# A change to a kernel

A Trainium2 kernel in Tile. Each change is traced through the code before it is run; then its result is given, and at the end why.

## The inputs

From the reference program:

~~~python
kernel_name = 'mk_metaformer_d2_conv_nchw96_1d9c43'
~~~

The reference program's inputs, by name, type and shape:

~~~text
x: float32 [2, 96, 96, 96]
L0_conv_in_proj_w: float32 [384, 96]
L0_conv_off1_w: float32 [192, 192, 3, 3]
L0_conv_off1_b: float32 [192]
L0_conv_bn_gamma: float32 [192]
L0_conv_bn_beta: float32 [192]
L0_conv_bn_mean: float32 [192]
L0_conv_bn_var: float32 [192]
L0_conv_off2_w: float32 [2, 192, 1, 1]
L0_conv_x_proj_weight: float32 [4, 38, 192]
L0_conv_dt_projs_weight: float32 [4, 192, 6]
L0_conv_dt_projs_bias: float32 [4, 192]
L0_conv_A_logs: float32 [768, 16]
L0_conv_Ds: float32 [768]
L0_conv_ln_gamma: float32 [192]
L0_conv_ln_beta: float32 [192]
L0_conv_out_proj_w: float32 [96, 192]
L0_ffn_W1: float32 [384, 96]
L0_ffn_b1: float32 [384]
L0_ffn_W2: float32 [96, 384]
L0_ffn_b2: float32 [96]
L1_conv_kv_w: float32 [192, 96]
L1_conv_q_w: float32 [96, 96]
L1_conv_lepe_w: float32 [96, 1, 5, 5]
L1_conv_lepe_b: float32 [96]
L1_conv_proj_w: float32 [96, 96]
L1_conv_proj_b: float32 [96]
L1_ffn_W1: float32 [384, 96]
L1_ffn_b1: float32 [384]
L1_ffn_W2: float32 [96, 384]
L1_ffn_b2: float32 [96]
~~~

## The kernel

This version passes the check below. Parts that the changes do not touch are left out, as marked.

~~~python
from contextlib import ExitStack
import concourse.bass as bass
import concourse.tile as tile
from concourse import mybir
from concourse.masks import make_identity
from concourse._compat import with_exitstack
F32 = mybir.dt.float32
HP = mybir.dt.float16
BF = mybir.dt.bfloat16
F8 = mybir.dt.float8e5
AF = mybir.ActivationFunctionType
ALU = mybir.AluOpType
AX = mybir.AxisListType
PSUM = bass.MemoryType.PSUM
DRAM = bass.MemoryType.DRAM
NB = 2
C = 96
HW = 96
NTOK = HW * HW
WIN = 6
NW = HW // WIN
SEQ = WIN * WIN
T = WIN * HW
# ... lines 24 to 31 stand in the diff
HD = 32
CELLS = HW // 2
NCELL = CELLS * CELLS
EPS_LNC = 1e-6
# ... lines 36 to 65 stand in the diff
            nc.tensor.matmul(
# ... lines 67 to 77 stand in the diff
            nc.tensor.matmul(
                py[:C, c, :H2],
                w.w2[:, m, :],
                h8[:, m, c * H2 : (c + 1) * H2],
                start=(m == 0),
                stop=(m == NM - 1),
# ... lines 84 to 91 stand in the diff
    def quantized(src, shape, name, keep8):
        f = tmp.tile(shape, F32, tag=name, name=pre + name)
        nc.sync.dma_start(f, src)
        q = (const if keep8 else tmp).tile(shape, F8, tag=pre + name + "q", name=pre + name + "q")
        nc.vector.tensor_copy(q, f, saturate=False)
        if keep8:
            return q
        g = const.tile(shape, F32, tag=pre + name + "g", name=pre + name + "g")
        nc.vector.tensor_copy(g, q)
        return g
    w.w1 = quantized(W1t, [C, HID], "w1", True)
    w.w2 = quantized(W2t, [128, NM, C], "w2", True)
# ... lines 104 to 110 stand in the diff
        nc.sync.dma_start(t, a[name])
        return t
    k.w_in = load("in_proj", [C, 4 * C])
    k.w_c1 = load("off1", [C, 2, 9, 2 * C])
    k.w_out = load("out_proj", [C, 2, C])
    k.dt_b = load("dt_b", [C, KG, 2])
    k.ln_g = load("ln_g", [C, 2])
    k.ln_b = load("ln_b", [C, 2])
    bnv = tmp.tile([C, 5, 2], F32, tag="bnv", name="bnv")
    nc.sync.dma_start(bnv, a["bn"])
    k.bn_s = cp.tile([C, 2], F32, tag="bn_s", name="bn_s")
    k.bn_t = cp.tile([C, 2], F32, tag="bn_t", name="bn_t")
    nc.scalar.activation(k.bn_s, bnv[:, 4, :], AF.Sqrt, bias=k.eps5[:C])
    nc.vector.reciprocal(k.bn_s, k.bn_s)
    nc.vector.tensor_tensor(k.bn_s, k.bn_s, bnv[:, 1, :], ALU.mult)
    nc.vector.tensor_tensor(k.bn_t, bnv[:, 0, :], bnv[:, 3, :], ALU.subtract)
    nc.vector.tensor_tensor(k.bn_t, k.bn_t, k.bn_s, ALU.mult)
    nc.vector.tensor_tensor(k.bn_t, k.bn_t, bnv[:, 2, :], ALU.add)
    off2 = tmp.tile([C, 4], F32, tag="off2", name="off2")
    nc.sync.dma_start(off2, a["off2"])
    k.w_off = cp.tile([C, 4, C], F32, tag="w_off", name="w_off")
    nc.vector.tensor_copy(k.w_off, off2.unsqueeze(2).to_broadcast([C, 4, C]))
    xp = tmp.tile([C, 2, KG, 6 + 2 * NS], F32, tag="xp", name="xp")
    nc.sync.dma_start(xp, a["x_proj"])
    k.w_dl = cp.tile([C, 2, 2, C], F32, tag="w_dl", name="w_dl")
# ... lines 136 to 189 stand in the diff
            nc.tensor.matmul(
                pi[:C, c, : 4 * HW],
                k.w_in[:, half * C : (half + 1) * C],
                xn[:, 4 * c : 4 * c + 4, :],
# ... lines 194 to 204 stand in the diff
        for c in range(2):
            nc.tensor.matmul(
                pz[:C, c, :H2],
                k.w_in[:, (2 + half) * C : (3 + half) * C],
                xn[:, 1 + 3 * c : 4 + 3 * c, :],
# ... lines 210 to 221 stand in the diff
        for ih in range(2):
            for tap in range(9):
                dy, dx = tap // 3, tap % 3
                for c in range(2):
                    nc.tensor.matmul(
                        pc[:C, c, :H2],
                        k.w_c1[:, ih, tap, oh * C : (oh + 1) * C],
                        xin[:, ih, 3 * c + dy : 3 * c + dy + 3, dx : dx + HW],
                        start=(n == 0),
# ... lines 231 to 244 stand in the diff
            for c in range(2):
                nc.tensor.matmul(
                    po[:C, c, :H2],
                    k.w_off[:, 2 * half + yx, :],
                    t[:, half, c * H2 : (c + 1) * H2],
# ... lines 250 to 302 stand in the diff
                    nc.tensor.matmul(
                        pt[:C, c, :H2],
                        k.w_dt[:, kg, half * C : (half + 1) * C],
                        xd[:, c, :],
# ... lines 307 to 408 stand in the diff
                )
            else:
                for c in range(2):
                    rows = yv[:, c].rearrange("p (w i j) -> p w i j", i=WIN, j=WIN)
                    nc.vector.tensor_tensor(
                        rows,
                        rows,
# ... lines 416 to 513 stand in the diff
        pool = lambda name, bufs, **kw: at.enter_context(tc.tile_pool(name=name, bufs=bufs, **kw))
        big = pool("att", 1)
        wk = pool("attw", 3)
        ps = pool("ps_s", 2, space=PSUM)
        pa = pool("ps_a", 2, space=PSUM)
# ... lines 519 to 521 left out
        for n0 in range(0, nblk, 12):
            pv = ps.tile([128, 3, 512], F32, tag="s", name="pv")
            for n in range(12):
                nc.tensor.matmul(
                    pv[:, n // 4, (n % 4) * C : (n % 4 + 1) * C],
                    xn[:, (n0 + n) * 128 : (n0 + n + 1) * 128],
# ... lines 528 to 537 left out
        for n0 in range(0, NTOK, 1536):
            pk = ps.tile([128, 3, 512], F32, tag="s", name="pk")
            for i in range(3):
                nc.tensor.matmul(
                    pk[:C, i, :], W.k, xn[:, n0 + i * 512 : n0 + (i + 1) * 512], start=True, stop=True
                )
            nc.scalar.copy(kH[:, n0 : n0 + 1536], pk[:C].rearrange("p i n -> p (i n)"))
# ... lines 545 to 560 left out
        for m in range(NCELL // 128):
            m18 = wk.tile([128, HEADS, NTOK // 512], F32, tag="m18", name="m18")
            for g in range(NTOK // 512):
                pm = ps.tile([128, 3, 512], F32, tag="s", name="pm")
                for hd in range(HEADS):
                    hs = slice(hd * HD, (hd + 1) * HD)
# ... lines 567 to 577 left out
        pt = pa.tile([128, 512], F32, tag="a", name="pt")
# ... lines 579 to 593 left out
        for mc in range(6):
# ... lines 595 to 597 left out
            for n in range(nblk):
# ... lines 599 to 607 left out
                for hd in range(HEADS):
                    hs = slice(hd * HD, (hd + 1) * HD)
# ... lines 610 to 626 left out
            for hd, row, lo, hi, i in parts:
# ... lines 628 to 630 left out
                pb = ps.tile([128, 3, 512], F32, tag="s", name="pb")
# ... lines 632 to 640 left out
                r0 = 1 + 8 * mc + lo // CELLS
# ... lines 642 to 647 left out
def _l1_rows(k, P, W, ffn, xn, xs, dist, x2, out, q):
    nc = k.nc
    R = 2 * WIN
    i0 = q * WIN
    rows = xn.rearrange("p (i r w) -> p i r w", r=2, w=HW)[:, i0 : i0 + WIN]
# ... lines 653 to 675 left out
    nc.scalar.activation(p9, p9, AF.Exp, scale=C**-0.5)
# ... lines 677 to 683 left out
    for g in range(4):
        lo, hi = max(y0 + 4 * g, 0), min(y0 + 4 * g + 4, HW)
# ... lines 686 to 695 left out
    for t in range(25):
        di, dj = t // 5, t % 5
        src = vch[:, di : di + R, dj : dj + HW]
# ... lines 699 to 705 left out
    for r in range(2):
        for t in range(9):
            di, dj = t // 3, t % 3
            pb = P.ps.tile(k.pshape, F32, tag="p", name="pb2")
            for i in range(WIN):
                nc.tensor.matmul(
                    pb[:C, i // 3, (i % 3) * HW : (i % 3 + 1) * HW],
                    p9[:, r * WIN + i, t : t + 1].to_broadcast([HW, C]),
                    k.ident[:HW, :HW],
# ... lines 715 to 717 left out
            ft = P.wk.tile([C, WIN, HW], F32, tag="ft", name="ft", bufs=3)
            for c in range(2):
                a0 = i0 + di + 3 * c
                nc.vector.tensor_tensor(
                    ft[:, 3 * c : 3 * c + 3].rearrange("p i (w s) -> p i w s", s=2),
                    pb[:C, c, :H2].rearrange("p (i w s) -> p i w s", i=3, s=2),
                    dist[:, a0 : a0 + 3, dj : dj + CELLS]
                    .unsqueeze(3)
                    .to_broadcast([C, 3, CELLS, 2]),
                    ALU.mult,
                )
            nc.gpsimd.tensor_tensor(accr[:, :, r], accr[:, :, r], ft, ALU.add)
    xr = P.wk.tile([C, 2 * T], F32, tag="xr", name="xr", bufs=2)
    nc.sync.dma_start(xr, x2[:, q * 2 * T : (q + 1) * 2 * T])
    af = acc.rearrange("p r w -> p (r w)")
    for c2 in range(2):
        pp = P.ps.tile(k.pshape, F32, tag="p", name="pp2")
        for c in range(2):
            n0 = c2 * T + c * H2
            nc.tensor.matmul(pp[:C, c, :H2], W.p, af[:, n0 : n0 + H2], start=True, stop=True)
        x3 = P.wk.tile([C, T], F32, tag="x3", name="x3", bufs=2)
        nc.vector.scalar_tensor_tensor(
            x3.rearrange("p (c n) -> p c n", c=2),
            pp[:C, :, :H2],
            W.pb,
            xr[:, c2 * T : (c2 + 1) * T].rearrange("p (c n) -> p c n", c=2),
            ALU.add,
# ... lines 745 to 751 stand in the diff
    nc = k.nc
    with ExitStack() as st:
        pool = lambda name, bufs, **kw: st.enter_context(tc.tile_pool(name=name, bufs=bufs, **kw))
        cp = pool("l1c", 1)
        W = Ctx()
        def load(name, shape):
            t = cp.tile(shape, F32, tag=name, name=name)
# ... lines 759 to 762 left out
        W.pb, W.lb, W.lw = load("proj_b", [C, 1]), load("lepe_b", [C, 1]), load("lepe_w", [C, 25])
        with tc.tile_pool(name="l1t", bufs=1) as tmp:
            ffn = _ffn_weights(k, cp, tmp, "f1", a["W1_1"], a["b1_1"], a["W2_1"], a["b2_1"])
        img = pool("img", 1)
        for b in range(NB):
            xn = img.tile([C, NTOK], F32, tag="xn", name="xn")
            xs = img.tile([C, CELLS + 2, CELLS + 2], F32, tag="xs", name="xs")
            dist = img.tile([C, CELLS + 2, CELLS + 2], F32, tag="dist", name="dist")
            nc.gpsimd.memset(xs, 0.0)
            nc.gpsimd.memset(dist, 0.0)
            with ExitStack() as ns:
                npool = ns.enter_context(tc.tile_pool(name="nrm", bufs=2))
                nps = ns.enter_context(tc.tile_pool(name="ps_n", bufs=3, space=PSUM))
                k.pshape = [128, 2, 512]
                for s in range(NW):
                    xt = npool.tile([C, 2, H2], F32, tag="xt", name="xt1")
                    nc.sync.dma_start(
# ... lines 780 to 786 stand in the diff
                    cells = xs[:, 1 + 3 * s : 4 + 3 * s, 1 : CELLS + 1]
                    nc.vector.tensor_tensor(cells, hs[:, 0:6:2], hs[:, 1:6:2], ALU.add)
                    nc.vector.tensor_scalar(cells, cells, 0.25, None, ALU.mult)
            _l1_attention(k, tc, W, xn, xs, dist)
            with ExitStack() as rs:
                P = Ctx()
                P.wk = rs.enter_context(tc.tile_pool(name="rw", bufs=1))
                P.ps = rs.enter_context(tc.tile_pool(name="ps_r", bufs=3, space=PSUM))
                P.p1 = rs.enter_context(tc.tile_pool(name="ps_l", bufs=2, space=PSUM))
                for q in range(CELLS // WIN):
                    _l1_rows(k, P, W, ffn, xn, xs, dist, x2d[b], out[b], q)
@with_exitstack
def tile_metaformer(ctx: ExitStack, tc: tile.TileContext, a, out):
# ... lines 800 to 805 stand in the diff
    def filled(name, shape, v):
        t = const.tile(shape, F32, tag=name, name=name)
        nc.gpsimd.memset(t, v)
        return t
    k.mean96 = filled("mean96", [C, C], 1.0 / C)
    k.mean192 = filled("mean192", [C, C], 1.0 / (2 * C))
    k.ones = filled("ones", [128, 32], 1.0)
    k.onesb = const.tile([128, 128], BF, tag="onesb", name="onesb")
# ... lines 814 to 819 stand in the diff
    _layer1(k, tc, a, x2d, out)
def _laid_out(i):
    import numpy as np
    by2 = lambda v: v.reshape(2, C).T
    l0, l1 = "L0_conv_", "L1_conv_"
    kv = i[l1 + "kv_w"].reshape(HEADS, 2, HD, C).transpose(3, 1, 0, 2).reshape(C, 2, C)
    a = {
        "x": i["x"],
        "in_proj": i[l0 + "in_proj_w"].T,
# ... lines 829 to 833 left out
        "x_proj": i[l0 + "x_proj_weight"].reshape(KG, 6 + 2 * NS, 2, C).transpose(3, 2, 0, 1),
        "dt_w": i[l0 + "dt_projs_weight"].transpose(0, 2, 1),
        "dt_b": i[l0 + "dt_projs_bias"].reshape(KG, 2, C).transpose(2, 0, 1),
        "A_logs": i[l0 + "A_logs"]
        .reshape(KG, 2, 8, NG, NS)
        .transpose(4, 2, 0, 1, 3)
        .reshape(128, KG * 2 * NG),
        "Ds": i[l0 + "Ds"].reshape(KG, 2, C).transpose(2, 0, 1),
        "ln_g": by2(i[l0 + "ln_gamma"]),
        "ln_b": by2(i[l0 + "ln_beta"]),
        "out_proj": i[l0 + "out_proj_w"].T.reshape(2, C, C).transpose(1, 0, 2),
        "k_w": kv[:, 0],
        "v_w": kv[:, 1],
        "q_w": i[l1 + "q_w"].T,
# ... lines 848 to 875 left out
~~~

## The check

Each version is built for the chip and then run in the instruction-level simulator with its race detector on. The run must end, and the outputs must be finite and agree with the reference within bounds. A version can fail by a data race, a semaphore race, a deadlock, NaN or inf, wrong values, a read of memory that it has not written, or a refusal by the build. The simulator fills memory that was never written with NaN and refuses most reads of bytes that still belong to an earlier tile. Tile gives a tile its slot at its first write; tiles of one tag take their slots in the order in which the code first writes them, while other ready work may be reordered; a deadlock over slots is found when the kernel is built.

## Change 1, to the kernel above

~~~diff
--- before.py
+++ after.py
@@ -24,8 +24,11 @@
 H2 = T // 2
 NS = 16
 KG = 4
+NQ = 4
+CB = 32
+NBL = C // CB
+PAST = 1e33
 NG = 12
-U = 3
 HID = 384
 NM = HID // 128
 HEADS = 3
@@ -36,30 +39,40 @@
 EPS = 1e-5
 class Ctx:
     pass
-def _ln(k, pool, psum, ptag, x, eps, out, pre):
+def _all(steps):
+    for _ in steps:
+        pass
+def _ln(k, pool, psum, ptag, x, eps, out, pre, tags=None, bufs=None):
     nc = k.nc
     n = x.shape[2]
+    t0, t1 = tags or (pre + "xc", pre + "sq")
     mu = psum.tile(k.pshape, F32, tag=ptag, name=pre + "mu")
     for c in range(2):
         nc.tensor.matmul(mu[:C, c, :n], k.mean96, x[:, c, :], start=True, stop=True)
-    xc = pool.tile([C, 2, n], F32, tag=pre + "xc", name=pre + "xc")
+    yield
+    xc = pool.tile([C, 2, n], F32, tag=t0, name=pre + "xc", bufs=bufs)
     nc.vector.tensor_tensor(xc, x, mu[:C, :2, :n], ALU.subtract)
-    sq = pool.tile([C, 2, n], F32, tag=pre + "sq", name=pre + "sq")
+    sq = pool.tile([C, 2, n], F32, tag=t1, name=pre + "sq", bufs=bufs)
     nc.scalar.activation(sq, xc, AF.Square)
+    yield
     va = psum.tile(k.pshape, F32, tag=ptag, name=pre + "va")
     for c in range(2):
         nc.tensor.matmul(va[:C, c, :n], k.mean96, sq[:, c, :], start=True, stop=True)
-    rs = pool.tile([C, 2, n], F32, tag=pre + "sq", name=pre + "rs")
-    nc.scalar.activation(rs, va[:C, :2, :n], AF.Sqrt, bias=eps[:C])
-    nc.vector.reciprocal(rs, rs)
+    yield
+    rs = sq
+    nc.scalar.activation(rs, va[:C, :2, :n], AF.Ln, bias=eps[:C])
+    nc.scalar.activation(rs, rs, AF.Exp, scale=-0.5)
+    yield
     kw = {"saturate": False} if out.dtype == F8 else {}
     nc.vector.tensor_tensor(out, xc, rs, ALU.mult, **kw)
-def _ffn(k, pool, psum, ptag, w, x1, out):
+    yield
+def _ffn(k, pool, psum, ptag, w, x1, out, tags=None, bufs=None):
     nc = k.nc
     x1v = x1.rearrange("p (c n) -> p c n", c=2)
     xq = pool.tile([C, 2, H2], F8, tag="fxq", name="fxq")
-    _ln(k, pool, psum, ptag, x1v, k.eps5, xq, "f")
+    yield from _ln(k, pool, psum, ptag, x1v, k.eps5, xq, "f", tags, bufs)
     h16 = pool.tile([128, NM, T], HP, tag="fh16", name="fh16")
+    h8 = pool.tile([128, NM, T], F8, tag="fh8", name="fh8")
     for m in range(NM):
         ph = psum.tile(k.pshape, F32, tag=ptag, name="fph")
         for c in range(2):
@@ -67,11 +80,12 @@
                 ph[:, c, :H2], w.w1[:, m * 128 : (m + 1) * 128], xq[:, c, :], start=True, stop=True
             )
         nc.scalar.copy(h16[:, m, :].rearrange("p (c n) -> p c n", c=2), ph[:, :2, :H2])
+        yield
         nc.vector.tensor_scalar(
             h16[:, m, :], h16[:, m, :], w.b1[:, m : m + 1], 0.0, ALU.add, ALU.max
         )
-    h8 = pool.tile([128, NM, T], F8, tag="fh8", name="fh8")
     nc.vector.tensor_copy(h8, h16, saturate=False)
+    yield
     py = psum.tile(k.pshape, F32, tag=ptag, name="fpy")
     for c in range(2):
         for m in range(NM):
@@ -84,8 +98,10 @@
             )
     y16 = pool.tile([C, T], HP, tag="fy16", name="fy16")
     nc.scalar.copy(y16.rearrange("p (c n) -> p c n", c=2), py[:C, :2, :H2])
+    yield
     nc.vector.tensor_scalar(y16, y16, w.b2, None, ALU.add)
     nc.vector.tensor_tensor(out, x1, y16, ALU.add)
+    yield
 def _ffn_weights(k, const, tmp, pre, W1t, b1t, W2t, b2t):
     nc = k.nc
     w = Ctx()
@@ -104,7 +120,7 @@
     w.b1 = quantized(b1t, [128, NM], "b1", False)
     w.b2 = quantized(b2t, [C, 1], "b2", False)
     return w
-def _l0_weights(k, a, cp, tmp):
+def _l0_weights(k, a, cp, tmp, ps, dram):
     nc = k.nc
     def load(name, shape):
         t = cp.tile(shape, F32, tag=name, name=name)
@@ -136,54 +152,86 @@
     nc.vector.memset(k.w_dl, 0.0)
     k.w_dt = cp.tile([C, KG, 2 * C], F32, tag="w_dt", name="w_dt")
     nc.vector.memset(k.w_dt, 0.0)
+    k.w_bc = cp.tile([C, 2, 2, 3, 2, NS], F32, tag="w_bc", name="w_bc")
     for kg in range(KG):
-        o, row = kg % 2, kg // 2 * 6
-        nc.vector.tensor_copy(k.w_dl[:, :, o, row : row + 6], xp[:, :, kg, 0:6])
-        nc.sync.dma_start(k.w_dt[row : row + 6, kg, :], a["dt_w"][kg])
-    k.w_bc = cp.tile([C, 2, KG, 2, 128], F32, tag="w_bc", name="w_bc")
-    for half in range(2):
-        for kg in range(KG):
-            nc.vector.tensor_copy(
-                k.w_bc[:, half, kg].rearrange("p b (n d) -> p b n d", n=NS),
-                xp[:, half, kg, 6:]
-                .rearrange("p (b n) -> p b n", b=2)
-                .unsqueeze(3)
-                .to_broadcast([C, 2, NS, 8]),
-            )
-    k.A = cp.tile([128, KG * 2 * NG], F32, tag="A", name="A")
-    nc.sync.dma_start(k.A, a["A_logs"])
-    nc.scalar.activation(k.A, k.A, AF.Exp)
-    nc.vector.tensor_scalar(k.A, k.A, -1.0, None, ALU.mult)
+        o, kk = kg % 2, kg // 2
+        nc.vector.tensor_copy(k.w_dl[:, :, o, kk * 6 : kk * 6 + 6], xp[:, :, kg, 0:6])
+        nc.sync.dma_start(k.w_dt[kk * 6 : kk * 6 + 6, kg, :], a["dt_w"][kg])
+        for j in range(3):
+            src = xp[:, :, kg, 6 : 6 + NS] if j < 2 else xp[:, :, kg, 6 + NS :]
+            nc.vector.tensor_copy(k.w_bc[:, :, o, j, kk, :], src)
+    k.selb = cp.tile([2 * CB, 2, NQ, 128], F32, tag="selb", name="selb")
+    for j in range(2):
+        rows = slice(CB * j, CB * j + CB)
+        for kk in range(2):
+            c0 = CB * j + NS * kk
+            for i in range(NQ):
+                nc.vector.tensor_copy(
+                    k.selb[rows, kk, i].rearrange("p (q c) -> p q c", c=CB),
+                    k.ident[rows, c0 + i : c0 + NS : NQ].unsqueeze(2).to_broadcast([CB, NQ, CB]),
+                )
+    k.fold = cp.tile([128, CB], F32, tag="fold", name="fold")
+    nc.vector.tensor_reduce(
+        k.fold, k.ident.rearrange("p (q c) -> p c q", c=CB), AX.X, ALU.add
+    )
+    ad = dram.tile([NS, KG * 2, C], F32, tag="ad", name="ad")
+    src = a["A_logs"].rearrange("(n d) (k g) -> n d k g", n=NS, g=NG)
+    for n in range(NS):
+        nc.sync.dma_start(ad[n].rearrange("k (d g) -> d k g", g=NG), src[n])
+    na = KG * 2 * NBL
+    at = tmp.tile([NQ * na, 128], F32, tag="at", name="at")
+    rows = ad.rearrange("(q i) k (b c) -> i (k b) q c", i=NQ, c=CB)
+    for i in range(NQ):
+        nc.sync.dma_start(
+            at[i * na : (i + 1) * na, :].rearrange("p (q c) -> p q c", c=CB), rows[i]
+        )
+    pa = ps.tile([128, 128], F32, tag="pa", name="pa")
+    nc.tensor.transpose(pa[:, : NQ * na], at, k.ident[: NQ * na, : NQ * na])
+    k.A = cp.tile([128, NQ, KG, 2, NBL], F32, tag="A", name="A")
+    Af = k.A.rearrange("p i k h b -> p (i k h b)")
+    nc.scalar.activation(Af, pa[:, : NQ * na], AF.Exp)
+    nc.vector.tensor_scalar(Af, Af, -1.0, -1e-30, ALU.mult, ALU.min)
     ds4 = tmp.tile([C, KG, 2], F32, tag="ds4", name="ds4")
     nc.sync.dma_start(ds4, a["Ds"])
     k.Dsum = cp.tile([C, 2], F32, tag="Dsum", name="Dsum")
     nc.vector.tensor_tensor(k.Dsum, ds4[:, 0], ds4[:, 1], ALU.add)
     nc.vector.tensor_tensor(k.Dsum, k.Dsum, ds4[:, 2], ALU.add)
     nc.vector.tensor_tensor(k.Dsum, k.Dsum, ds4[:, 3], ALU.add)
-    k.sel = cp.tile([128, 11 + C], F32, tag="sel", name="sel")
-    nc.vector.memset(k.sel, 0.0)
-    nc.vector.tensor_reduce(
-        k.sel[:, 11:107].rearrange("p (d g) -> p d g", g=NG)[:, :, 0],
-        k.ident.rearrange("p (n d) -> p d n", n=NS),
-        AX.X,
-        ALU.add,
-    )
-def _l0_front(k, P, x, b, s):
+def _l0_front(k, P, f, x, b, s):
     nc = k.nc
-    f = Ctx()
     r0 = WIN * s - 1
     lo, hi = max(r0, 0), min(r0 + 8, HW)
-    f.xt = P.hand.tile([C, 8, HW], F32, tag="xt", name="xt")
+    temp = lambda shape, name: P.front.tile(shape, F32, tag="g", name=name, bufs=5)
+    half2 = lambda v: v.rearrange("p (c n) -> p c n", c=2)
+    xt = temp([C, 8, HW], "xt")
     if lo > r0:
-        nc.gpsimd.memset(f.xt[:, 0, :], 0.0)
+        nc.gpsimd.memset(xt[:, 0, :], 0.0)
     if hi < r0 + 8:
-        nc.gpsimd.memset(f.xt[:, 7, :], 0.0)
-    nc.sync.dma_start(f.xt[:, lo - r0 : hi - r0, :], x[b, :, lo:hi, :])
-    xn = P.front.tile([C, 8, HW], F32, tag="xn", name="xn")
-    halves = lambda t: t.rearrange("p (c r) w -> p c (r w)", c=2)
-    _ln(k, P.front, P.ps, "p", halves(f.xt), k.eps6, halves(xn), "a")
+        nc.gpsimd.memset(xt[:, 7, :], 0.0)
+    nc.sync.dma_start(xt[:, lo - r0 : hi - r0, :], x[b, :, lo:hi, :])
     xin = P.front.tile([C, 2, 8, HW + 2], F32, tag="xin", name="xin")
     nc.gpsimd.memset(xin[:, :, :, 0 : HW + 2 : HW + 1], 0.0)
+    yield
+    halves = lambda v: v.rearrange("p (c r) w -> p c (r w)", c=2)
+    mu = P.ps.tile(k.pshape, F32, tag="p", name="amu")
+    for c in range(2):
+        nc.tensor.matmul(mu[:C, c, :384], k.mean96, halves(xt)[:, c, :], start=True, stop=True)
+    yield
+    xc = temp([C, 2, 384], "axc")
+    nc.vector.tensor_tensor(xc, halves(xt), mu[:C, :, :384], ALU.subtract)
+    rs = temp([C, 2, 384], "ars")
+    nc.scalar.activation(rs, xc, AF.Square)
+    yield
+    va = P.ps.tile(k.pshape, F32, tag="p", name="ava")
+    for c in range(2):
+        nc.tensor.matmul(va[:C, c, :384], k.mean96, rs[:, c, :], start=True, stop=True)
+    yield
+    nc.scalar.activation(rs, va[:C, :, :384], AF.Ln, bias=k.eps6[:C])
+    nc.scalar.activation(rs, rs, AF.Exp, scale=-0.5)
+    yield
+    xn = temp([C, 8, HW], "xn")
+    nc.gpsimd.tensor_tensor(halves(xn), xc, rs, ALU.mult)
+    yield
     for half in range(2):
         pi = P.ps.tile(k.pshape, F32, tag="p", name="pi")
         for c in range(2):
@@ -194,11 +242,13 @@
                 start=True,
                 stop=True,
             )
+        yield
         for c in range(2):
             nc.scalar.copy(
                 xin[:, half, 4 * c : 4 * c + 4, 1 : HW + 1],
                 pi[:C, c, : 4 * HW].rearrange("p (r w) -> p r w", w=HW),
             )
+        yield
     f.zs = P.hand.tile([C, 2, T], F32, tag="zs", name="zs")
     for half in range(2):
         pz = P.ps.tile(k.pshape, F32, tag="p", name="pz")
@@ -210,12 +260,14 @@
                 start=True,
                 stop=True,
             )
+        yield
         nc.scalar.activation(
             f.zs[:, half].rearrange("p (w c i j) -> p c i w j", w=NW, c=2, i=3),
             pz[:C, :, :H2].rearrange("p c (i w j) -> p c i w j", i=3, w=NW),
             AF.Silu,
         )
-    t = P.front.tile([C, 2, T], F32, tag="g", name="t", bufs=3)
+        yield
+    t = temp([C, 2, T], "t")
     for oh in range(2):
         pc = P.ps.tile(k.pshape, F32, tag="p", name="pc")
         n = 0
@@ -231,14 +283,16 @@
                         stop=(n == 17),
                     )
                 n += 1
+                yield
         nc.scalar.activation(
-            t[:, oh].rearrange("p (c n) -> p c n", c=2),
+            half2(t[:, oh]),
             pc[:C, :, :H2],
             AF.Gelu,
             bias=k.bn_t[:, oh : oh + 1],
             scale=k.bn_s[:, oh : oh + 1],
         )
-    fr = P.front.tile([C, 2, WIN, HW], F32, tag="fr", name="fr")
+        yield
+    fr = temp([C, 2, WIN, HW], "fr")
     for yx in range(2):
         po = P.ps.tile(k.pshape, F32, tag="p", name="po")
         for half in range(2):
@@ -250,53 +304,81 @@
                     start=(half == 0),
                     stop=(half == 1),
                 )
+        yield
         nc.scalar.activation(
             fr[:, yx].rearrange("p (c r) w -> p c (r w)", c=2), po[:C, :, :H2], AF.Tanh
         )
+        yield
     nc.vector.tensor_scalar(fr, fr, 0.5, 0.5, ALU.mult, ALU.add)
-    fy = fr[:, 0].unsqueeze(1).to_broadcast([C, 2, WIN, HW])
-    fx = fr[:, 1].unsqueeze(1).to_broadcast([C, 2, WIN, HW])
-    v = xin[:, :, 1:8, 1 : HW + 1]
-    dif = P.front.tile([C, 2, 7, HW], F32, tag="g", name="dif", bufs=3)
-    nc.vector.tensor_tensor(dif, xin[:, :, 1:8, 2 : HW + 2], v, ALU.subtract)
-    top = P.front.tile([C, 2, WIN, HW], F32, tag="g", name="top", bufs=3)
-    nc.vector.tensor_tensor(top, dif[:, :, 0:6], fx, ALU.mult)
-    nc.vector.tensor_tensor(top, top, v[:, :, 0:6], ALU.add)
-    bot = P.front.tile([C, 2, WIN, HW], F32, tag="g", name="bot", bufs=3)
-    nc.vector.tensor_tensor(bot, dif[:, :, 1:7], fx, ALU.mult)
-    nc.vector.tensor_tensor(bot, bot, v[:, :, 1:7], ALU.add)
-    nc.vector.tensor_tensor(bot, bot, top, ALU.subtract)
-    nc.vector.tensor_tensor(bot, bot, fy, ALU.mult)
-    f.xs = [P.hand.tile([C, 2, T], F32, tag=f"xs{o}", name=f"xs{o}") for o in range(2)]
+    yield
+    xs0 = P.hand.tile([C, 2, T], F32, tag="xs0", name="xs0")
+    xs1 = P.front.tile([C, 2, T], F32, tag="xs1", name="xs1")
+    f.xs0 = xs0
+    dif = temp([C, 2, 7, HW], "dif")
+    top = temp([C, 2, WIN, HW], "top")
+    bot = temp([C, 2, WIN, HW], "bot")
+    fy, fx = fr[:, 0], fr[:, 1]
+    g = nc.gpsimd
     for half in range(2):
-        nc.vector.tensor_tensor(
-            f.xs[0][:, half].rearrange("p (w i j) -> p i w j", w=NW, i=WIN),
+        v = xin[:, half, 1:8, 1 : HW + 1]
+        g.tensor_tensor(dif[:, half], xin[:, half, 1:8, 2 : HW + 2], v, ALU.subtract)
+        g.tensor_tensor(top[:, half], dif[:, half, 0:6], fx, ALU.mult)
+        yield
+        g.tensor_tensor(top[:, half], top[:, half], v[:, 0:6], ALU.add)
+        g.tensor_tensor(bot[:, half], dif[:, half, 1:7], fx, ALU.mult)
+        yield
+        g.tensor_tensor(bot[:, half], bot[:, half], v[:, 1:7], ALU.add)
+        g.tensor_tensor(bot[:, half], bot[:, half], top[:, half], ALU.subtract)
+        yield
+        g.tensor_tensor(bot[:, half], bot[:, half], fy, ALU.mult)
+        g.tensor_tensor(
+            xs0[:, half].rearrange("p (w i j) -> p i w j", w=NW, i=WIN),
             top[:, half].rearrange("p i (w j) -> p i w j", w=NW),
             bot[:, half].rearrange("p i (w j) -> p i w j", w=NW),
             ALU.add,
         )
-        nc.gpsimd.tensor_copy(
-            f.xs[1][:, half].rearrange("p (w j i) -> p w j i", w=NW, j=WIN),
-            f.xs[0][:, half].rearrange("p (w i j) -> p w j i", w=NW, i=WIN),
-        )
-    f.dl, f.du = [None] * KG, [None] * KG
-    for o in range(2):
+        yield
+        g.tensor_copy(
+            xs1[:, half].rearrange("p (w j i) -> p w j i", w=NW, j=WIN),
+            xs0[:, half].rearrange("p (w i j) -> p w j i", w=NW, i=WIN),
+        )
+        yield
+    f.dl, f.du, f.bc, f.cd = [None] * KG, [None] * KG, [None] * 2, [None] * 2
+    for o, xs in enumerate((xs0, xs1)):
+        pb = P.ps.tile(k.pshape, F32, tag="p", name="pb")
+        for half in range(2):
+            for c in range(2):
+                nc.tensor.matmul(
+                    pb[: 3 * CB, c, :H2],
+                    k.w_bc[:, half, o].rearrange("p j k n -> p (j k n)"),
+                    xs[:, half, c * H2 : (c + 1) * H2],
+                    start=(half == 0),
+                    stop=(half == 1),
+                )
+        yield
+        f.bc[o] = P.hand.tile([3 * CB, T], F32, tag=f"bc{o}", name=f"bc{o}")
+        nc.scalar.copy(half2(f.bc[o]), pb[: 3 * CB, :, :H2])
+        f.cd[o] = P.dram.tile([2, NQ, NQ, T], F32, tag="c_d", name="c_d")
+        nc.sync.dma_start(f.cd[o].rearrange("k q i t -> (k q i) t"), f.bc[o][2 * CB : 3 * CB, :])
         pd = P.ps.tile(k.pshape, F32, tag="p", name="pd")
         for half in range(2):
             for c in range(2):
                 nc.tensor.matmul(
                     pd[:C, c, :H2],
                     k.w_dl[:, half, o, :],
-                    f.xs[o][:, half, c * H2 : (c + 1) * H2],
+                    xs[:, half, c * H2 : (c + 1) * H2],
                     start=(half == 0),
                     stop=(half == 1),
                 )
+        yield
         xd = P.front.tile([C, 2, H2], F32, tag="xd", name="xd")
         nc.scalar.copy(xd, pd[:C, :, :H2])
         for kk in range(2):
             kg = o + 2 * kk
-            dl = P.front.tile([C, 2, T], F32, tag="dl", name="dl")
-            du = P.front.tile([C, 2, T], F32, tag="du", name="du")
+            dl = temp([C, 2, T], "dl")
+            du = temp([C, 2, T], "du")
+            f.dl[kg] = P.dram.tile([2, CB, NBL, T], F32, tag="dl_d", name="dl_d")
+            f.du[kg] = P.dram.tile([2, CB, NBL, T], F32, tag="du_d", name="du_d")
             for half in range(2):
                 pt = P.ps.tile(k.pshape, F32, tag="p", name="pt")
                 for c in range(2):
@@ -307,102 +389,228 @@
                         start=True,
                         stop=True,
                     )
+                yield
                 bias = k.dt_b[:, kg, half : half + 1]
-                e = P.front.tile([C, 2, H2], F32, tag="e", name="e")
-                nc.scalar.activation(e, pt[:C, :, :H2], AF.Abs, bias=bias)
+                e = P.front.tile([C, T], F32, tag="e", name="e", bufs=2)
+                nc.scalar.activation(half2(e), pt[:C, :, :H2], AF.Abs, bias=bias)
+                r = P.front.tile([C, T], F32, tag="r", name="r", bufs=2)
+                nc.scalar.activation(half2(r), pt[:C, :, :H2], AF.Relu, bias=bias)
                 nc.scalar.activation(e, e, AF.Exp, scale=-1.0)
-                r = P.front.tile([C, 2, H2], F32, tag="r", name="r")
-                nc.vector.tensor_scalar(r, pt[:C, :, :H2], bias, 0.0, ALU.add, ALU.max)
-                w = P.front.tile([C, 2, H2], F32, tag="w", name="w")
-                nc.vector.tensor_scalar(w, e, 1.0, None, ALU.add)
+                w = dl[:, half]
+                nc.scalar.activation(w, e, AF.Identity, bias=k.one[:C])
+                yield
                 nc.vector.scalar_tensor_tensor(e, w, 1.0, e, ALU.subtract, ALU.subtract)
                 nc.scalar.activation(w, w, AF.Ln)
-                nc.vector.tensor_tensor(w, w, e, ALU.subtract)
-                nc.vector.tensor_tensor(
-                    dl[:, half].rearrange("p (c n) -> p c n", c=2), w, r, ALU.add
-                )
-            nc.vector.tensor_tensor(du, dl, f.xs[o], ALU.mult)
-            f.dl[kg] = P.dram.tile([2, C, T], F32, tag="dl_d", name="dl_d")
-            f.du[kg] = P.dram.tile([2, C, T], F32, tag="du_d", name="du_d")
-            nc.sync.dma_start(f.dl[kg].rearrange("h p t -> p h t"), dl)
-            nc.sync.dma_start(f.du[kg].rearrange("h p t -> p h t"), du)
-    return f
-def _repeated(d, half, g0):
-    return (
-        d[half]
-        .rearrange("(d g) t -> d g t", g=NG)[:, g0 : g0 + U, :]
-        .rearrange("d g t -> d (g t)")
-        .unsqueeze(0)
-        .to_broadcast([NS, 8, U * T])
+                yield
+                g.tensor_tensor(r, r, e, ALU.subtract)
+                g.tensor_tensor(w, w, r, ALU.add)
+                yield
+                g.tensor_tensor(du[:, half], w, xs[:, half], ALU.mult)
+                g.memset(w[:, (SEQ - 1 if kk else 0) :: SEQ], PAST)
+                yield
+            for n in range(NBL):
+                for src, dst in ((dl, f.dl[kg]), (du, f.du[kg])):
+                    nc.sync.dma_start(
+                        dst[:, :, n, :].rearrange("h c t -> c h t"), src[CB * n : CB * n + CB]
+                    )
+            yield
+def _l0_back(k, P, f, ffn, res, dst):
+    nc = k.nc
+    Y = f.Y
+    half2 = lambda v: v.rearrange("p (c n) -> p c n", c=2)
+    temp = lambda name: P.back.tile([C, T], F32, tag="b", name=name, bufs=3)
+    xr = P.back.tile([C, T], F32, tag="xr", name="xr")
+    nc.sync.dma_start(xr.rearrange("p (i w) -> p i w", w=HW), res)
+    mu = P.ps.tile(k.pshape, F32, tag="p", name="ymu")
+    for c in range(2):
+        for half in range(2):
+            nc.tensor.matmul(
+                mu[:C, c, :H2],
+                k.mean192,
+                Y[:, half, c * H2 : (c + 1) * H2],
+                start=(half == 0),
+                stop=(half == 1),
+            )
+    yield
+    Yv = Y.rearrange("p h (c n) -> p h c n", c=2)
+    nc.vector.tensor_tensor(
+        Yv, Yv, mu[:C, :, :H2].unsqueeze(1).to_broadcast([C, 2, 2, H2]), ALU.subtract
     )
-def _l0_scan(k, P, f):
+    yield
+    va = P.ps.tile(k.pshape, F32, tag="p", name="yva")
+    for half in range(2):
+        sq = temp("ysq")
+        nc.scalar.activation(sq, Y[:, half], AF.Square)
+        for c in range(2):
+            nc.tensor.matmul(
+                va[:C, c, :H2],
+                k.mean192,
+                sq[:, c * H2 : (c + 1) * H2],
+                start=(half == 0),
+                stop=(half == 1),
+            )
+        yield
+    rs = temp("yrs")
+    nc.scalar.activation(half2(rs), va[:C, :, :H2], AF.Ln, bias=k.eps5[:C])
+    nc.scalar.activation(rs, rs, AF.Exp, scale=-0.5)
+    yield
+    for half in range(2):
+        Yh = Y[:, half]
+        nc.vector.scalar_tensor_tensor(
+            Yh, Yh, k.ln_g[:, half : half + 1], rs, ALU.mult, ALU.mult
+        )
+        nc.vector.scalar_tensor_tensor(
+            Yh, Yh, k.ln_b[:, half : half + 1], f.zs[:, half], ALU.add, ALU.mult
+        )
+        yield
+    pp = P.ps.tile(k.pshape, F32, tag="p", name="pp")
+    for c in range(2):
+        for half in range(2):
+            nc.tensor.matmul(
+                pp[:C, c, :H2],
+                k.w_out[:, half, :],
+                Y[:, half, c * H2 : (c + 1) * H2],
+                start=(half == 0),
+                stop=(half == 1),
+            )
+    yield
+    x1 = P.back.tile([C, T], F32, tag="x1", name="x1")
+    x1v, xrv = (v.rearrange("p (i w) -> p i w", w=HW) for v in (x1, xr))
+    for c in range(2):
+        cols = slice(c * HW // 2, (c + 1) * HW // 2)
+        nc.vector.tensor_tensor(
+            x1v[:, :, cols].rearrange("p i (w j) -> p w i j", j=WIN),
+            xrv[:, :, cols].rearrange("p i (w j) -> p w i j", j=WIN),
+            pp[:C, c, :H2].rearrange("p (w i j) -> p w i j", i=WIN, j=WIN),
+            ALU.add,
+        )
+    yield
+    x2 = P.back.tile([C, T], F32, tag="x2", name="x2")
+    yield from _ffn(k, P.back, P.ps, "p", ffn, x1, x2, tags=("b", "b"), bufs=3)
+    nc.sync.dma_start(dst, x2)
+    yield
+def _layer0(k, tc, a, x, x2d):
     nc = k.nc
-    Y = P.back.tile([C, 2, T], F32, tag="Y", name="Y")
-    for o in range(2):
-        bc = []
-        for kk in range(2):
-            t = P.bc.tile([128, 2, T], F32, tag="bc", name="bc")
-            for j in range(2):
-                pb = P.ps.tile(k.pshape, F32, tag="p", name="pb")
-                for half in range(2):
-                    for c in range(2):
-                        nc.tensor.matmul(
-                            pb[:, c, :H2],
-                            k.w_bc[:, half, o + 2 * kk, j, :],
-                            f.xs[o][:, half, c * H2 : (c + 1) * H2],
-                            start=(half == 0),
-                            stop=(half == 1),
-                        )
-                nc.scalar.copy(t[:, j].rearrange("p (c n) -> p c n", c=2), pb[:, :, :H2])
-            bc.append(t)
-        for half in range(2):
-            py = P.ps.tile(k.pshape, F32, tag="y", name="py", bufs=1)
-            n, last = 0, 2 * NG - 1
-            for kk in range(2):
-                kg = o + 2 * kk
-                for g0 in range(0, NG, U):
-                    dA = P.rep.tile([128, U, T], F32, tag="dA", name="dA", bufs=3)
-                    h = P.rep.tile([128, U, T], F32, tag="h", name="h", bufs=4)
-                    nc.sync.dma_start(
-                        dA.rearrange("p g t -> p (g t)"), _repeated(f.dl[kg], half, g0)
-                    )
-                    nc.sync.dma_start(
-                        h.rearrange("p g t -> p (g t)"), _repeated(f.du[kg], half, g0)
-                    )
-                    for g in range(U):
-                        i = (kg * 2 + half) * NG + g0 + g
-                        nc.scalar.activation(dA[:, g], dA[:, g], AF.Exp, scale=k.A[:, i : i + 1])
-                    first = 0 if kk == 0 else SEQ - 1
-                    nc.vector.memset(
-                        dA.rearrange("p g (w t) -> p (g w) t", t=SEQ)[:, :, first], 0.0
-                    )
-                    nc.vector.tensor_tensor(
-                        h, h, bc[kk][:, 0].unsqueeze(1).to_broadcast([128, U, T]), ALU.mult
-                    )
-                    d0 = dA.rearrange("p g t -> p (g t)")
-                    d1 = h.rearrange("p g t -> p (g t)")
-                    if kk:
-                        d0, d1 = d0[:, ::-1], d1[:, ::-1]
-                    nc.vector.tensor_tensor_scan(d1, d0, d1, 0.0, ALU.mult, ALU.add)
-                    nc.gpsimd.tensor_tensor(
-                        h, h, bc[kk][:, 1].unsqueeze(1).to_broadcast([128, U, T]), ALU.mult
-                    )
-                    for g in range(U):
-                        for c in range(2):
-                            nc.tensor.matmul(
-                                py[:C, c, :H2],
-                                k.sel[:, 11 - g0 - g : 11 - g0 - g + C],
-                                h[:, g, c * H2 : (c + 1) * H2],
-                                start=(n == 0),
-                                stop=(n == last),
-                            )
-                        n += 1
-            yv = Y[:, half].rearrange("p (c n) -> p c n", c=2)
+    with ExitStack() as st:
+        P = Ctx()
+        pool = lambda name, bufs, **kw: st.enter_context(tc.tile_pool(name=name, bufs=bufs, **kw))
+        cp = pool("l0c", 1)
+        P.dram = pool("scr", 8, space=DRAM)
+        with ExitStack() as ws:
+            tmp = ws.enter_context(tc.tile_pool(name="l0t", bufs=1))
+            wps = ws.enter_context(tc.tile_pool(name="l0p", bufs=1, space=PSUM))
+            _l0_weights(k, a, cp, tmp, wps, P.dram)
+            ffn = _ffn_weights(k, cp, tmp, "f0", a["W1_0"], a["b1_0"], a["W2_0"], a["b2_0"])
+        P.front = pool("front", 1)
+        P.hand = pool("hand", 2)
+        P.rep = pool("rep", 2)
+        P.back = pool("back", 1)
+        P.ps = pool("ps0", 1, space=PSUM)
+        k.pshape = [128, 2, 512]
+        stripes = [(b, s) for b in range(NB) for s in range(NW)]
+        F = [Ctx() for _ in stripes]
+        secs = [(n, o, h, kk) for n in range(len(stripes)) for o in range(2) for h in range(2)
+                for kk in range(2)]
+        rep, dec, cre, brp, hs = {}, {}, {}, {}, {}
+        def load_section(s):
+            if s >= len(secs):
+                return
+            n, o, h, kk = secs[s]
+            kg = o + 2 * kk
+            tiles = []
+            for name, d in (("dlr", F[n].dl[kg]), ("dur", F[n].du[kg])):
+                t = P.rep.tile([128, NBL, T], F32, tag=name, name=name)
+                nc.sync.dma_start(
+                    t.rearrange("p b t -> p (b t)"),
+                    d[h].rearrange("c b t -> c (b t)").unsqueeze(0).to_broadcast([NQ, CB, NBL * T]),
+                )
+                tiles.append(t)
+            rep[s] = tiles
+        def decay(j):
+            s, i = divmod(j, NQ)
+            if s >= len(secs):
+                return
+            n, o, h, kk = secs[s]
+            c_rep = P.rep.tile([128, T], F32, tag="cre", name="cre", bufs=3)
+            nc.sync.dma_start(
+                c_rep, F[n].cd[o][kk, :, i, :].unsqueeze(1).to_broadcast([NQ, CB, T])
+            )
+            cre[j] = c_rep
+            dA = P.rep.tile([128, 2, NBL, H2], F32, tag="dA", name="dA", bufs=3)
+            for blk in range(NBL):
+                nc.scalar.activation(
+                    dA[:, :, blk, :],
+                    rep[s][0][:, blk, :].rearrange("p (c n) -> p c n", c=2),
+                    AF.Exp,
+                    scale=k.A[:, i, o + 2 * kk, h, blk : blk + 1],
+                )
+            dec[j] = dA
+        def b_rows(u):
+            j, c = divmod(u, 2)
+            s, i = divmod(j, NQ)
+            if s >= len(secs):
+                return
+            n, o, h, kk = secs[s]
+            pB = P.ps.tile([128, 512], F32, tag="B", name="pB", bufs=2)
+            rows = slice(CB * c, CB * c + CB)
+            nc.tensor.matmul(
+                pB[:, :H2],
+                k.selb[rows, kk, i, :],
+                F[n].bc[o][rows, c * H2 : (c + 1) * H2],
+                start=True,
+                stop=True,
+            )
+            brp[u] = pB
+        def scan(u):
+            j, c = divmod(u, 2)
+            s, i = divmod(j, NQ)
+            kk = secs[s][3]
+            toks = slice(c * H2, (c + 1) * H2)
+            bp = P.ps.tile([128, 1024], F32, tag="b", name="bp")
+            bv = bp[:, : NBL * H2]
+            nc.vector.tensor_tensor(
+                bv.rearrange("p (b n) -> p b n", b=NBL),
+                rep[s][1][:, :, toks],
+                brp.pop(u)[:, :H2].unsqueeze(1).to_broadcast([128, NBL, H2]),
+                ALU.mult,
+            )
+            h = P.rep.tile([128, NBL, H2], F32, tag="h", name="h", bufs=4)
+            hv = h.rearrange("p b n -> p (b n)")
+            dv = dec[j][:, c].rearrange("p b n -> p (b n)")
+            if kk:
+                hv, dv, bv = hv[:, ::-1], dv[:, ::-1], bv[:, ::-1]
+            nc.vector.tensor_tensor_scan(hv, dv, bv, 0.0, ALU.mult, ALU.add)
+            nc.gpsimd.tensor_tensor(
+                h, h, cre[j][:, toks].unsqueeze(1).to_broadcast([128, NBL, H2]), ALU.mult
+            )
+            hs[u] = h
+        def states(u):
+            j, c = divmod(u, 2)
+            s, i = divmod(j, NQ)
+            n, o, h, kk = secs[s]
+            if u % 16 == 0:
+                P.py = P.ps.tile(k.pshape, F32, tag="y", name="py")
+            ht = hs.pop(u)
+            for blk in range(NBL):
+                nc.tensor.matmul(
+                    P.py[CB * blk : CB * blk + CB, c, :H2],
+                    k.fold,
+                    ht[:, blk, :],
+                    start=(kk == 0 and i == 0),
+                    stop=(kk == 1 and i == NQ - 1),
+                )
+        def collect(u):
+            n, o, h, kk = secs[u // 8]
+            f = F[n]
+            py = P.py
+            if o == 0 and h == 0:
+                f.Y = P.hand.tile([C, 2, T], F32, tag="Y", name="Y")
+            yv = f.Y[:, h].rearrange("p (c n) -> p c n", c=2)
             if o == 0:
                 nc.vector.scalar_tensor_tensor(
                     yv,
-                    f.xs[0][:, half].rearrange("p (c n) -> p c n", c=2),
-                    k.Dsum[:, half : half + 1],
+                    f.xs0[:, h].rearrange("p (c n) -> p c n", c=2),
+                    k.Dsum[:, h : h + 1],
                     py[:C, :, :H2],
                     ALU.mult,
                     ALU.add,
@@ -416,98 +624,50 @@
                         py[:C, c, :H2].rearrange("p (w j i) -> p w i j", i=WIN, j=WIN),
                         ALU.add,
                     )
-    return Y
-def _l0_back(k, P, f, Y, ffn, dst):
-    nc = k.nc
-    mu = P.ps.tile(k.pshape, F32, tag="p", name="ymu")
-    for c in range(2):
-        for half in range(2):
-            nc.tensor.matmul(
-                mu[:C, c, :H2],
-                k.mean192,
-                Y[:, half, c * H2 : (c + 1) * H2],
-                start=(half == 0),
-                stop=(half == 1),
-            )
-    Yv = Y.rearrange("p h (c n) -> p h c n", c=2)
-    nc.vector.tensor_tensor(
-        Yv, Yv, mu[:C, :, :H2].unsqueeze(1).to_broadcast([C, 2, 2, H2]), ALU.subtract
-    )
-    va = P.ps.tile(k.pshape, F32, tag="p", name="yva")
-    for half in range(2):
-        sq = P.back.tile([C, T], F32, tag="ysq", name="ysq")
-        nc.scalar.activation(sq, Y[:, half], AF.Square)
-        for c in range(2):
-            nc.tensor.matmul(
-                va[:C, c, :H2],
-                k.mean192,
-                sq[:, c * H2 : (c + 1) * H2],
-                start=(half == 0),
-                stop=(half == 1),
-            )
-    rs = P.back.tile([C, T], F32, tag="yrs", name="yrs")
-    nc.scalar.activation(
-        rs.rearrange("p (c n) -> p c n", c=2), va[:C, :, :H2], AF.Sqrt, bias=k.eps5[:C]
-    )
-    nc.vector.reciprocal(rs, rs)
-    nc.vector.tensor_tensor(Y, Y, rs.unsqueeze(1).to_broadcast([C, 2, T]), ALU.mult)
-    for half in range(2):
-        nc.vector.tensor_scalar(
-            Y[:, half],
-            Y[:, half],
-            k.ln_g[:, half : half + 1],
-            k.ln_b[:, half : half + 1],
-            ALU.mult,
-            ALU.add,
-        )
-    nc.vector.tensor_tensor(Y, Y, f.zs, ALU.mult)
-    pp = P.ps.tile(k.pshape, F32, tag="p", name="pp")
-    for c in range(2):
-        for half in range(2):
-            nc.tensor.matmul(
-                pp[:C, c, :H2],
-                k.w_out[:, half, :],
-                Y[:, half, c * H2 : (c + 1) * H2],
-                start=(half == 0),
-                stop=(half == 1),
-            )
-    x1 = P.back.tile([C, WIN, HW], F32, tag="x1", name="x1")
-    for c in range(2):
-        cols = slice(c * HW // 2, (c + 1) * HW // 2)
-        nc.vector.tensor_tensor(
-            x1[:, :, cols].rearrange("p i (w j) -> p w i j", j=WIN),
-            f.xt[:, 1:7, cols].rearrange("p i (w j) -> p w i j", j=WIN),
-            pp[:C, c, :H2].rearrange("p (w i j) -> p w i j", i=WIN, j=WIN),
-            ALU.add,
-        )
-    x2 = P.back.tile([C, T], F32, tag="x2", name="x2", bufs=2)
-    _ffn(k, P.back, P.ps, "p", ffn, x1.rearrange("p i w -> p (i w)"), x2)
-    nc.sync.dma_start(dst, x2)
-def _layer0(k, tc, a, x, x2d):
-    nc = k.nc
-    with ExitStack() as st:
-        P = Ctx()
-        pool = lambda name, bufs, **kw: st.enter_context(tc.tile_pool(name=name, bufs=bufs, **kw))
-        cp = pool("l0c", 1)
-        with tc.tile_pool(name="l0t", bufs=1) as tmp:
-            _l0_weights(k, a, cp, tmp)
-            ffn = _ffn_weights(k, cp, tmp, "f0", a["W1_0"], a["b1_0"], a["W2_0"], a["b2_0"])
-        P.front = pool("front", 1)
-        P.hand = pool("hand", 2)
-        P.bc = pool("bc", 3)
-        P.rep = pool("rep", 3)
-        P.back = pool("back", 1)
-        P.dram = pool("scr", 8, space=DRAM)
-        P.ps = pool("ps0", 3, space=PSUM)
-        k.pshape = [128, 2, 512]
-        stripes = [(b, s) for b in range(NB) for s in range(NW)]
-        ready = _l0_front(k, P, x, *stripes[0])
-        for n, (b, s) in enumerate(stripes):
-            f = ready
-            Y = _l0_scan(k, P, f)
-            if n + 1 < len(stripes):
-                ready = _l0_front(k, P, x, *stripes[n + 1])
-            _l0_back(k, P, f, Y, ffn, x2d[b, :, s * T : (s + 1) * T])
+        def back(n):
+            b, s = stripes[n]
+            return _l0_back(
+                k, P, F[n], ffn, x[b, :, s * WIN : (s + 1) * WIN, :], x2d[b, :, s * T : (s + 1) * T]
+            )
+        front = lambda n: _l0_front(k, P, F[n], x, *stripes[n])
+        nu, lag = 64, 2
+        _all(front(0))
+        load_section(0)
+        decay(0)
+        decay(1)
+        b_rows(0)
+        total = len(secs) * 8
+        for u in range(total + lag + 2):
+            n, v = divmod(u, nu)
+            if u < total:
+                if u % 8 == 0:
+                    load_section(u // 8 + 1)
+                if u % 2 == 0:
+                    decay(u // 2 + 2)
+                b_rows(u + 1)
+                scan(u)
+            if u >= lag + 1 and (u - lag - 1) % 16 == 15:
+                collect(u - lag - 1)
+            if 0 <= u - lag < total:
+                states(u - lag)
+            if u >= total:
+                continue
+            if v == lag + 2:
+                steps = []
+                if n:
+                    steps.append(back(n - 1))
+                if n + 1 < len(stripes):
+                    steps.append(front(n + 1))
+                done = 0
+            if v > lag + 1:
+                want = k.nsteps * (v - lag - 1) // (nu - 9 - lag - 1)
+                while steps and (done < want or v >= nu - 9):
+                    try:
+                        next(steps[0])
+                        done += 1
+                    except StopIteration:
+                        steps.pop(0)
+        _all(back(len(stripes) - 1))
 def _l1_attention(k, tc, W, xn, xs, dist):
     nc = k.nc
     with ExitStack() as at:
@@ -745,7 +905,7 @@
             ALU.add,
         )
         y = P.wk.tile([C, T], F32, tag="y", name="y", bufs=2)
-        _ffn(k, P.wk, P.ps, "p", ffn, x3, y)
+        _all(_ffn(k, P.wk, P.ps, "p", ffn, x3, y))
         row = q * R + c2 * WIN
         nc.sync.dma_start(out[:, row : row + WIN, :].rearrange("c r w -> c (r w)"), y)
 def _layer1(k, tc, a, x2d, out):
@@ -780,7 +940,7 @@
                         xt.rearrange("p c n -> p (c n)"), x2d[b, :, s * T : (s + 1) * T]
                     )
                     xo = xn[:, s * T : (s + 1) * T]
-                    _ln(k, npool, nps, "p", xt, k.eps6, xo.rearrange("p (c n) -> p c n", c=2), "n")
+                    _all(_ln(k, npool, nps, "p", xt, k.eps6, xo.rearrange("p (c n) -> p c n", c=2), "n"))
                     hs = npool.tile([C, WIN, CELLS], F32, tag="hs", name="hs")
                     xw = xo.rearrange("p (i w t) -> p i w t", w=CELLS, t=2)
                     nc.vector.tensor_tensor(hs, xw[:, :, :, 0], xw[:, :, :, 1], ALU.add)
@@ -800,6 +960,7 @@
     nc = tc.nc
     k = Ctx()
     k.nc = nc
+    k.nsteps = 150
     const = ctx.enter_context(tc.tile_pool(name="const", bufs=1))
     k.ident = const.tile([128, 128], F32, tag="ident", name="ident")
     make_identity(nc, k.ident)
@@ -814,6 +975,7 @@
     nc.gpsimd.memset(k.onesb, 1.0)
     k.eps6 = filled("eps6", [128, 1], EPS_LNC)
     k.eps5 = filled("eps5", [128, 1], EPS)
+    k.one = filled("one", [128, 1], 1.0)
     scratch = ctx.enter_context(tc.tile_pool(name="x2d", bufs=1, space=DRAM))
     x2d = scratch.tile([NB, C, NTOK], F32, tag="x2d", name="x2d")
     _layer0(k, tc, a, a["x"], x2d)
~~~

### Trace

1. Hunks in order.
 - Constants: NQ=4, CB=32, NBL=3, PAST=1e33; U goes.
 - `_ln`, `_ffn`: become generators; rsqrt by Ln and Exp; `rs = sq`; optional `tags` and `bufs`.
 - `_l0_weights`: new `w_bc`, `selb`, `fold`, DRAM `ad`, `at`, PSUM `pa`, new layout of `k.A`; `sel` goes.
 - `_l0_front`: tag "g" with 5 slots, GpSimd arithmetic, `bc0`/`bc1`, DRAM `c_d`, `dl_d`, `du_d`.
 - `_l0_back`: tag "b" with 3 slots, a reload `xr`.
 - `_layer0`: pipeline of `load_section`, `decay`, `b_rows`, `scan`, `states`, `collect`; PSUM tags p, B, b, y.
 - Layer 1 calls wrapped in `_all`; `k.nsteps`; `k.one`.

2. PSUM. In `ps0`, "p" is [128,2,512] F32 with one slot (2 banks), "B" is one bank times 2, "b" [128,1024] is 2 banks, "y" is 2 banks: 2+2+2+2 = 8. `wps` closes with `ws` before `ps0` opens. It fits exactly.

3. SBUF, bytes per partition.
 - front: g 5×5376=26880, xin 6272, xs1 4608, xd 2304, e 4608, r 4608: 49280.
 - hand: 2×(zs 4608 + xs0 4608 + bc0 2304 + bc1 2304 + Y 4608)=36864.
 - rep: dlr and dur 27648, cre 6912, dA 20736, h 13824: 69120.
 - back: b 6912, xr, x1, x2 6912, fxq 576, fh16 3456, fh8 1728, fy16 1152: 20736.
 - Sum 176000. The same sum for the old pools is 54656+33792+13824+48384+27648=178304. In `l0c`, `w_bc` shrinks from 8192 to 1536, while `selb` 4096 and `fold` 128 come in and `sel` 428 goes. The total falls, so space closes.

4. Does the state numbering agree? `selb[r, kk, i, 32q+c]` = ident[r, 32j+16kk+i+4q], so partition 32q+c picks B row 16kk+4q+i, state n=4q+i. `ad.rearrange("(q i) k (b c) -> i (k b) q c")` also gives n=4q+i. C goes out as `"k q i t -> (k q i) t"` from rows 64..95, row 16kk+4q+i, and `cd[kk, :, i, :]` repeats each q over 32 partitions. `fold` has a one at c for all four q. All four agree.

5. A. `src` is `(n d) (k g)` and `_laid_out` orders n, d, kg, half, g; channel is 12d+g, which `"k (d g) -> d k g"` writes. `at` has 4×24=96 rows, column i·24+(kg·2+h)·3+b after the transpose, the order of `k.A [128, NQ, KG, 2, NBL]`. `pa` is written over :96 and read over :96. `dl_d` is [2,CB,NBL,T], filled by `src[CB*n : CB*n+CB]`, so channel 32b+c lands on partition c of block b, matching.

6. Is the window reset still right? Old code set dA to 0. Now `g.memset(w[:, (SEQ - 1 if kk else 0) :: SEQ], PAST)` sets delta to 1e33, after `du` has read `w`. With A ≤ -1e-30 the product is at most -1000, so Exp gives 0; with A near -16 it is -1.6e34, finite. A chunk is 288 = 8×36 tokens, so each chunk and block starts at a window edge, and the reversed walk meets token 35 of a window first. `tensor_tensor_scan` with initial 0.0 needs no carry over chunks. No inf unless A_logs were enormous (product above 3.4e38).

7. Softplus: e=exp(-|x|), w=e+1, e=(w-1)-e, w=ln w, r=relu-e, w=w+r. It is the same sum in another order. `k.one` is filled in `tile_metaformer` before `_layer0`.

8. Operand rules. `bv` is a VectorE write to PSUM in F32, with one SBUF input and one PSUM input (`brp`). The scan has `dv` in SBUF and `bv` in PSUM. This keeps within the Trainium skill's PSUM page: at most one PSUM tensor input, 4-byte writes. `bv` runs over 864 columns in two banks; the advanced page speaks of several banks for a read, and the Trainium skill does not say it for a write, so a small doubt remains. GpSimd operands (h, cre, xin, fr, dl, du, xs and others) are all SBUF.

9. PE tiles. `b_rows` uses 32 rows starting at 32c for both operands, and B is held twice (`j < 2`), so rows 32..63 hold valid B. Could two row tiles meet in one bank? u even is row tile 0, u odd row tile 1, each into its own `pB`. Reuse of a slot waits on the VectorE read of its former tile, so they are ordered. `states` writes 32 partitions at 0, 32, 64 in bank c, each with K=128: one row tile, separate quadrants.

10. Accumulation in `py`. At u=0 (kk=0, i=0, c=0) start on bank 0, three quadrants; at u=1 start on bank 1. Then u=2..15 add; stop at kk=1, i=3, that is u=14 and 15. One group per bank × quadrant, so no `first_mm` clears another's bits. The conv group `pc` yields midway, but it sits in tag "p" banks, apart from "y".

11. `collect`. Iteration u=18 calls `collect(15)` first, then `states(16)`, which makes the new `py`. `secs[15//8]` is o=0, h=0, kk=1. Last: u=total+2 collects total-1; the range ends at total+3, where u-3=total has remainder 0. Closed by `range(total + lag + 2)`.

12. Rings.
 - `decay(u//2+2)` at u=2j: cre/dA j+2 takes slot of j-1, last read in scan(2j-1). Three slots suffice.
 - `b_rows(u+1)` precedes scan(u) and takes the slot of u-1, already scanned.
 - h(u) takes the slot of u-4, consumed by states at iteration u-2.
 - dlr for section s+1 is loaded at u=8s, over s-1, whose decays and scans are issued; decay(4s+4) at u=8s+4 finds it.

13. Stripe hand-over. Is front(n+1) complete before `load_section` asks for `F[n+1].dl`? That call is at v=56; at v=55 the test `v >= nu - 9` drains `steps`. Last collect of stripe n-1 falls at v=2, back(n-1) starts at v=4. back(n-1) precedes front(n+1), so zs, xs0 and bc of n+1 replace those of n-1 after their last reads. Y(n) is first written at v=18 over Y(n-2), whose back ended in stripe n-1. `dl_d`: 4 per stripe; `c_d`: 2 per stripe. Stripe 31 has only back(30); back(31) follows the loop.

14. One-slot "p". Could a tile be wanted while the last still has readers ahead? In front: amu is subtracted before ava; each pi, pz, pc, po, pb, pd, pt is read before the next is written. In back and ffn the same, and the two generators run one after the other through `steps[0]`. Tag "g": xt, xc, rs, xn, t, then fr on xt's slot; dif, top, bot first written in the order made, then dl and du; before dl and du at most fr, dif, top, bot live. Tag "b": ysq, ysq, yrs, fxc, fsq, at most two live in ffn. No cycle.

15. `_l0_front` numerics: edge rows are zero, ln(eps) is finite, xc=0, giving 0. Ln/Exp in place of Sqrt/reciprocal shifts values by small relative errors, which may flip a few F8 roundings; a slight risk. Without `tags`, `bufs=None` goes to `pool.tile`, and whether that means the pool's own count lies in the builder.

16. Weighing. No fault was met. The riskiest new access is the VectorE product into two-bank `bp` and its reversed scan; the single-PSUM-input operands in `scan` meet the input rule, and the small doubt of step 8 about two banks remains. Remaining doubt: tolerance and builder details. The forecast is that it passes.

Verdict before the run: it passes the check (chance of passing: 83 in 100).

### Result

The version passed the check.

## Why change 1 passed

A near version read memory that it had not written, or went out of bounds:

~~~text
RuntimeError: Attempt to read data for psum tensor py_940 (id: 72) accessed memory that's potentially conflicting with
  - py_632 (line 592, id: 31)
~~~

From that version to this one:

~~~diff
--- before.py
+++ after.py
@@ -647,8 +647,8 @@
                 b_rows(u + 1)
                 scan(u)
+            if u >= lag + 1 and (u - lag - 1) % 16 == 15:
+                collect(u - lag - 1)
             if 0 <= u - lag < total:
                 states(u - lag)
-            if u >= lag + 1 and (u - lag - 1) % 16 == 15:
-                collect(u - lag - 1)
             if u >= total:
                 continue
~~~

The easiest place to break is the hand-over of the single-slot `py`. `states` rebinds `P.py` when `u % 16 == 0`, while `collect` takes whatever `P.py` then names.

In the loop, `collect(u - lag - 1)` stands above `states(u - lag)`. At u=18 `collect(15)` therefore still gets the tile filled by `states(0)` to `states(15)`, and only then does `states(16)` make the next one.

In the near version the two calls are swapped. `states(16)` rebinds `P.py` and writes only the c=0 half, since u=16 gives c=0. `collect(15)` then reads both halves through `py[:C, :, :H2]`. The c=1 half still belongs to the earlier tile, which fits the message: a read of `py_940` touches memory of `py_632`. The message names two `py` tiles but not the halves, so the c=1 half is the likely one.

The deciding rule comes from the code (the rebinding of `P.py`) and from the check: most reads of bytes that still belong to an earlier tile are refused, as this one was.

The trace in hindsight. The forecast was right. Step 11 decided it: "Iteration u=18 calls `collect(15)` first, then `states(16)`, which makes the new `py`". It did not say what the reverse order would do, and step 16 ranked the two-bank `bp` as riskier.

Step 8 is false where it says of a multi-bank PSUM access "the Trainium skill does not say it for a write". The SBUF page lists measured VectorE PSUM writes with a later step of one 2 KiB row, the second block landing in the next bank.

The recounted sums hold: 176000 against 178304 bytes, 8 banks, last collect at total+2. Step 15 left `bufs=None` and the tolerance open; the pass settles both for this check. What a chip does is not run.

To carry over. When a software pipeline keeps the current accumulator tile in a shared name, check at each group boundary that the collecting read is issued before the call that rebinds the name, and which part of the new tile has been written by then.
